# A change to a kernel

A Trainium2 kernel in raw Bass. Each change is traced through the code before it is run; then its result is given, and at the end why.

## The inputs

From the reference program:

~~~python
kernel_name = 'mk_vit_tower_d2_tok_img256_r4_e4b103'
~~~

The reference program's inputs, by name, type and shape:

~~~text
x: float32 [4, 3, 224, 224]
L0_tok_ln1_g: float32 [192]
L0_tok_ln1_b: float32 [192]
L0_tok_W1: float32 [192, 64]
L0_tok_b1: float32 [64]
L0_tok_ln2_g: float32 [64]
L0_tok_ln2_b: float32 [64]
L0_tok_Wp1: float32 [64, 64]
L0_tok_bp1: float32 [64]
L0_tok_lnp_g: float32 [64]
L0_tok_lnp_b: float32 [64]
L0_tok_Wp2: float32 [64, 64]
L0_tok_bp2: float32 [64]
L0_attn_wq: float32 [64, 64]
L0_attn_wk: float32 [64, 64]
L0_attn_wv: float32 [64, 64]
L0_attn_wa: float32 [64, 128]
L0_attn_wg: float32 [64, 64]
L0_attn_wo: float32 [64, 64]
L0_attn_gn_weight: float32 [64]
L0_attn_gn_bias: float32 [64]
L0_attn_bias: float32 [64]
L0_ffn_sW1: float32 [64, 64]
L0_ffn_sb1: float32 [64]
L0_ffn_sW2: float32 [64, 128]
L0_ffn_sb2: float32 [128]
L0_ffn_sW3: float32 [128, 64]
L0_ffn_sb3: float32 [64]
L0_ffn_eW1: float32 [4, 64, 128]
L0_ffn_eb1: float32 [4, 128]
L0_ffn_eW2: float32 [4, 128, 64]
L0_ffn_eb2: float32 [4, 64]
L0_ffn_eW3: float32 [4, 64, 64]
L0_ffn_eb3: float32 [4, 64]
L0_ffn_gW: float32 [64, 4]
L0_ffn_gb: float32 [4]
L1_attn_Q: float32 [8, 32, 64]
L1_attn_K: float32 [8, 32, 64]
L1_attn_VO: float32 [8, 64, 64]
L1_ffn_router_w: float32 [8, 64]
L1_ffn_w1: float32 [8, 64, 64]
L1_ffn_b1: float32 [8, 64]
L1_ffn_w2: float32 [8, 64, 64]
L1_ffn_b2: float32 [8, 64]
~~~

## The kernel

This version passes the check below. Parts that the changes do not touch are left out, as marked.

~~~python
from contextlib import ExitStack
import numpy as np
import concourse.bass as bass
from concourse import mybir
from concourse.alu_op_type import AluOpType as ALU
F32 = mybir.dt.float32
F32R = mybir.dt.float32r
ACT = mybir.ActivationFunctionType
AX = mybir.AxisListType
B, C, IMG, PS = 4, 3, 224, 8
NP = IMG // PS
TOK = NP * NP
HALF = TOK // 2
HCOL = NP // 2
D = 64
FEAT = C * PS * PS
KF = FEAT // 2
REP = 3
# ... lines 19 to 21 left out
HEADS, R = 8, 32
# ... lines 23 to 28 left out
GT = 98
NGT = HALF // GT
NQ = 2 * NGT
HROWS = 98
OJ, OC = 2, HCOL // 2
GROUPS = 7
class Tally:
# ... lines 36 to 40 left out
    def now(self):
        return self.reg + self.n
# ... lines 43 to 45 left out
    before = {t: t.n for t in per}
# ... lines 47 to 63 left out
TABLE_B = [("ident", 128), ("center", 128), ("mean", 128), ("router", R), ("mw1", PAIRS * 128),
# ... lines 65 to 74 left out
def build(nc, x, table_a, table_b, out):
    ctx = ExitStack()
    with ctx:
        def sem(name):
            return ctx.enter_context(nc.semaphore(name))
# ... lines 80 to 82 left out
        H = sb(ctx, "H", [128, B, HALF])
# ... lines 84 to 136 left out
        zi = sb(reg2, "zi", [GT, NQ])
        part = sb(reg2, "part", [GT, 3, NQ * D])
        acc = sb(reg2, "acc", [GT, 2, NQ * D])
        OUT = sb(reg2, "OUT", [GT, 2 * B, NQ * D])
# ... lines 141 to 158 left out
        P = ctx.enter_context(nc.psum_tensor("P", [128, 8, 512], F32))
        def bank(n, w=HALF):
            return P[:, n, 0:w]
        def A(name, rows=128):
            lo, hi = COLS_A[name]
            return wa[0:rows, lo:hi]
        def Bt(name, rows=128):
            lo, hi = COLS_B[name]
            return wb[0:rows, lo:hi]
        def col(name, n=0, rows=128):
            lo = COLS_A[name][0] + n
            return wa[0:rows, lo:lo + 1]
        def square_buf(S):
            return sqm if S == 5 else sq
        def rstd_buf(S):
            return rsm if S == 5 else rs
        TOK2, POOL3, GATE, MOE0, ATT, MOE1 = range(6)
        pixels_in, wa_in, wb_in = sem("pixels_in"), sem("wa_in"), sem("wb_in")
        xf_in = [sem(f"xf_in{b}") for b in range(B)]
        vec_step, act_step = sem("vec_step"), sem("act_step")
        split0, split1, high_done, w0_split, w1_split = sem("split0"), sem("split1"), sem("high_done"), sem("w0_split"), sem("w1_split")
        w1_full, w1_ready, wp1_full, wp1_ready = sem("w1_full"), sem("w1_ready"), sem("wp1_full"), sem("wp1_ready")
        eps_set, woy_ready, sel0_ready, sel1_ready = sem("eps_set"), sem("woy_ready"), sem("sel0_ready"), sem("sel1_ready")
        stats_ready, sd_ready, xn_ready = sem("stats_ready"), sem("sd_ready"), sem("xn_ready")
        turned, xT_ready, patch_full, t0_done = sem("turned"), sem("xT_ready"), sem("patch_full"), sem("t0_done")
        vo_full, vb_ready = sem("vo_full"), sem("vb_ready")
        squared_vec = sem("squared_vec")
        centred, squared, var_full, rstd_ready, normed = (sem("centred"), sem("squared"), sem("var_full"),
                                                          sem("rstd_ready"), sem("normed"))
        main_full, silu_ready, h0_ready = sem("main_full"), sem("silu_ready"), sem("h0_ready")
        h_ready = sem("h_ready")
        rows_cleared = sem("rows_cleared")
        logits_out, logits_turned = sem("logits_out"), sem("logits_turned")
        logits_full, expo_in, expo_out, gates_ready = (sem("logits_full"), sem("expo_in"), sem("expo_out"),
                                                       sem("gates_ready"))
        hid_full, hid_done = sem("hid_full"), sem("hid_done")
        wbc_full, wbc_done, moe_full = sem("wbc_full"), sem("wbc_done"), sem("moe_full")
        qk_full, qk_hi, qk_lo = sem("qk_full"), sem("qk_hi"), sem("qk_lo")
        xv_full, xv_done, slots_set = sem("xv_full"), sem("xv_done"), sem("slots_set")
        slot_in = [sem(f"slot_in{s}") for s in range(4)]
        value_in = [sem(f"value_in{s}") for s in range(4)]
        mrow_in = [sem(f"mrow_in{s}") for s in range(4)]
        rows_out = sem("rows_out")
        max_full, max_done, mhl_ready = sem("max_full"), sem("max_done"), sem("mhl_ready")
        turn_full, turn_done = sem("turn_full"), sem("turn_done")
        st_full, exp_done, av_done, ctx_done = sem("st_full"), sem("exp_done"), sem("av_done"), sem("ctx_done")
        proj_full, proj_done, block_done = sem("proj_full"), sem("proj_done"), sem("block_done")
        sums, grouped, summed, join_full = sem("sums"), sem("grouped"), sem("summed"), sem("join_full")
        stored = [sem(f"stored{b}") for b in range(B)]
# ... lines 208 to 213 stand in the diff
            for b in range(B + 1):
                if b >= 1:
                    for p in range(E0 // 2):
                        for h in range(2):
                            index["l2", b - 1, p, h] = n
                            n += 1
                    for h in range(2):
                        index["s2", b - 1, h] = n
                        n += 1
                    index["wT", b - 1] = n
                    n += 1
                if b < B:
                    index["s1", b] = n
                    n += 1
                    for e in range(E0):
                        for h in range(2):
                            index["l1", b, e, h] = n
                            n += 1
            base = n
            order = [("g1", c, p, h) for c in range(3) for p in range(PAIRS) for h in range(2)]
            order += [("wT1", b) for b in range(B)] + [("g1", 3, p, h) for p in range(PAIRS) for h in range(2)]
            order += [("out", b, part) for b in range(B) for part in range(2)]
            for n, key in enumerate(order):
                index[key] = base + n
            return index, base
        HID, HID1 = hid_index()
        def ring(k):
# ... lines 241 to 243 left out
        def wait_centred(engine, S, b):
            if S == TOK2:
                engine.wait_ge(t0_done, GROUPS)
            elif S == POOL3:
                engine.wait_ge(main_full, b + 1)
            else:
                engine.wait_ge(centred, 4 * (S - GATE) + b + 1)
        def bias_of(S):
            return biasc[:, S - POOL3:S - POOL3 + 1] if S in (POOL3, GATE, MOE0) else None
        def rows_bank(S, b):
            return bank(4 + b if S == MOE0 else b)
        def var_bank(S, b):
            return bank(b if S == MOE0 else 4 + b)
        @block.sync
        def _(sync):
# ... lines 259 to 264 left out
            for b in range(B):
                sync.wait_ge(normed, 4 * ATT + b + 1)
# ... lines 267 to 269 left out
            def fill_stacks(i, s):
                rows = slice(s * R, (s + 1) * R)
                for dst, src in ((Qs[0:R, s, :], QKH[rows, 0, i, :]), (Qs[R:2 * R, s, :], QKH[rows, 0, i, :]),
                                 (Qs[2 * R:3 * R, s, :], QKL[rows, 0, i, :]),
                                 (Ks[0:R, s, :], QKH[rows, 1, i, :]), (Ks[R:2 * R, s, :], QKL[rows, 1, i, :]),
                                 (Ks[2 * R:3 * R, s, :], QKH[rows, 1, i, :])):
# ... lines 276 to 311 left out
            rows = out.rearrange("b (k i h j cd) d -> b i k h j (cd d)", k=REP, i=NP, h=2, j=OJ)
            for b in range(B):
                sync.wait_ge(hid_done, HID["out", b, 1] + 1)
                for j in range(OJ):
                    for k in range(REP):
                        sync.dma_start(rows[b, :, k, :, j, :], OT[j * NP:(j + 1) * NP, b, :, :]).then_inc(stored[b], 16)
# ... lines 318 to 320 left out
        def _(scalar):
            scalar.dma_start(wa[:, 0:EARLY_A], table_a[:, 0:EARLY_A]).then_inc(wa_in, 16)
            steps = Tally()
# ... lines 324 to 330 left out
                                         bias=col("ln1_b", k, KF), scale=col("ln1_g", k, KF)).then_inc(xT_ready, 1)
            def tokens_out(g, p):
                scalar.wait_ge(patch_full, g + 1)
                nc.scalar.activation(
                    state.rearrange("p b (j i) -> p b j i", i=NP)[:, :, bass.ds(2 * g, 2), :].rearrange("p b j i -> p j b i"),
                    P[:, 4 + p, 0:2 * T].rearrange("p (j b i) -> p j b i", j=2, b=B), ACT.Identity,
                    bias=b1c[:, :]).then_inc(t0_done, 1)
            scalar.wait_ge(eps_set, 1)
            scalar.wait_ge(wa_in, 16)
            scalar.wait_ge(w1_ready, 1)
            deviations(0, 0)
            deviations(1, 1)
            turned_patches(0, 0)
            def cycle(g, p):
                deviations(g + 1, 1 - p)
                turned_patches(g, p)
                tokens_out(g - 1, 1 - p)
            def two(i):
                cycle(2 * i + 1, 1)
                cycle(2 * i + 2, 0)
            repeat(scalar, 0, 2, {}, two)
            cycle(5, 1)
            turned_patches(6, 0)
            tokens_out(5, 1)
            tokens_out(6, 0)
            def norm(S):
                for b in range(2):
# ... lines 358 to 379 stand in the diff
                    scalar.wait_ge(normed, 4 * S + b + 1)
                    for h in range(2):
                        nc.scalar.activation(xs[0:D, b, h * HALF:(h + 1) * HALF], xhat[h * D:(h + 1) * D, b, :], ACT.Copy)\
                          .then_inc(high_done, 1)
            high_parts(MOE0, xs0)
            def exponents(gate, n):
                src, dst = (gate.dif, gate.ex) if n == 0 else (gate.d21, gate.e21)
                nc.scalar.activation(dst, src, ACT.Exp).then_inc(expo_out, 1)
            def hidden(key, dst, func, bias=None, rows=128, width=HALF):
                k = HID[key]
                scalar.wait_ge(hid_full, k + 1)
                nc.scalar.activation(dst, P[0:rows, ring(k)[0], 0:width], func, **({} if bias is None else dict(bias=bias)))\
                  .then_inc(hid_done, 1)
            for b in range(B + 1):
                if b >= 1:
                    c = b - 1
                    if c >= 1:
                        scalar.wait_ge(moe_full, c)
                    if c == 0:
                        scalar.wait_ge(expo_in, 2)
                        exponents(gate0, 1)
                    for p in range(E0 // 2):
                        for h in range(2):
                            hidden(("l2", c, p, h), h2[:, p, h, :], ACT.Relu, col("eb2", p))
                    for h in range(2):
                        hidden(("s2", c, h), s2[:, h, :], ACT.Relu, col("sb2"))
                    hidden(("wT", c), wT0[:, :], ACT.Copy, rows=96)
# ... lines 407 to 416 left out
            norm(ATT)
            for b in range(B):
                for k in range(8):
                    qk, group, h = k // 4, k // 2 % 2, k % 2
                    scalar.wait_ge(qk_full, 8 * b + k + 1)
                    nc.scalar.activation(QKH[:, qk, 2 * b + group, h * HALF:(h + 1) * HALF], bank(4 + k % 4), ACT.Copy)\
# ... lines 423 to 433 left out
            def context_out(n, first):
# ... lines 435 to 437 left out
                nc.scalar.activation(CT[:, :], bank(6), ACT.Copy).then_inc(ctx_done, 1)
# ... lines 439 to 447 left out
            def group_out(i):
                scalar.wait_ge(sums, 3 * i + 3)
                nc.scalar.activation(OUT[:, i, :], acc[:, 0, :], ACT.Copy).then_inc(grouped, 1)
# ... lines 451 to 453 left out
            norm(MOE1)
            high_parts(MOE1, xs1)
# ... lines 456 to 464 left out
            def gelus(b):
                for p in range(PAIRS):
                    for h in range(2):
                        hidden(("g1", b, p, h), g1[:, b, p, h, :], ACT.Gelu, Bt("mb1")[:, p:p + 1])
            for b in range(3):
                gelus(b)
            for b in range(B):
                hidden(("wT1", b), wT1[:, b, :], ACT.Copy, rows=96)
# ... lines 473 to 477 left out
        def _(pool):
            def heads(i, first=False, final=False):
                for s, (dst, a, b_) in enumerate(((acc[:, 0, :], part[:, 0, :], part[:, 1, :]),
# ... lines 481 to 487 left out
                    nc.gpsimd.tensor_tensor(dst, a, b_, ALU.add).then_inc(sums, 1)
# ... lines 489 to 494 left out
        def _(pe):
            def mm(dst, lhsT, rhs, start=True, stop=True, **more):
                return nc.tensor.matmul(dst, lhsT, rhs, start=start, stop=stop, **more)
            pe.wait_ge(wa_in, 16)
            w1_t = A("w1_t", D)
            for k in range(2):
                mm(P[0:KF, 7, k * D:(k + 1) * D], w1_t[:, k * KF:(k + 1) * KF], A("c64", D))
            for h in range(2):
                last = mm(P[h * D:(h + 1) * D, 7, FEAT:FEAT + 1], A("c64", D), A("b1", D))
            last.then_inc(w1_full, 1)
            def turn(g, p):
                pe.wait_ge(xn_ready, g + 1)
                for q in range(4):
                    for k in range(2):
                        last = nc.tensor.transpose(P[0:KF, 2 * p + k, q * T:(q + 1) * T], xn[:, p, q, k * KF:(k + 1) * KF],
                                                   A("ident", T)[:, 0:T])
                last.then_inc(turned, 1)
            def project(g, p):
                pe.wait_ge(xT_ready, 2 * g + 2)
                for k in range(2):
                    for h in range(2):
                        last = mm(P[h * D:(h + 1) * D, 4 + p, 0:2 * T], w1c[:, k, :], xT[:, p, k, 2 * T * h:2 * T * (h + 1)],
                                  k == 0, k == 1)
                last.then_inc(patch_full, 1)
            turn(0, 0)
            pe.wait_ge(w1_ready, 1)
            def two(i):
                turn(2 * i + 1, 1)
                project(2 * i, 0)
                turn(2 * i + 2, 0)
# ... lines 525 to 541 stand in the diff
            last.then_inc(vo_full, 1)
            mm(P[:, 1, 0:128], A("wp1_t"), Bt("center"))
            mm(P[:, 2, 0:128], A("wp2_t"), Bt("center"))
            mm(P[:, 2, 128:256], A("wo_t"), Bt("center"))
            for n, name in enumerate(("bp1", "bp2", "abias")):
                last = mm(P[:, 1, 128 + n:129 + n], Bt("center"), col(name))
            last.then_inc(wp1_full, 1)
            norm(TOK2)
# ... lines 550 to 563 stand in the diff
            for b in range(B):
                pe.wait_ge(normed, 4 * GATE + b + 1)
                mm(bank(b), A("wg"), xhat[:, b, :]).then_inc(main_full, 1)
# ... lines 567 to 576 stand in the diff
            def logits(weights, gate, S):
                for b in range(B):
                    pe.wait_ge(normed, 4 * S + b + 1)
                    last = mm(P[b * R:(b + 1) * R, 4, 0:HALF], weights, xhat[:, b, :])
                last.then_inc(logits_full, 1)
                pe.wait_ge(logits_out, 1 + (S == MOE1))
                for ct in range(NGT):
                    last = nc.tensor.transpose(P[0:GT, 4, ct * 128:(ct + 1) * 128], gate.lt[:, ct * GT:(ct + 1) * GT], Bt("ident"))
                last.then_inc(logits_turned, 1)
            def bank_of(key, first):
                k = HID[key]
                n, size = ring(k)
                if k - size >= first:
                    pe.wait_ge(hid_done, k - size + 1)
                elif k < size:
                    pe.wait_ge(h_ready, k + 1)
                return n
            def gate_rows(key, wsp, b, first):
                n = bank_of(key, first)
                for ct in range(NGT):
                    last = nc.tensor.transpose(P[0:96, n, ct * GT:(ct + 1) * GT], wsp[:, ct * B + b, :].bitcast(F32),
                                               Bt("ident", GT)[:, 0:GT])
                last.then_inc(hid_full, 1)
            ew2 = A("ew2").rearrange("p (e n) -> p e n", e=E0)
            ew3 = A("ew3").rearrange("p (e n) -> p e n", e=E0 // 2)
            sw2 = A("sw2").rearrange("p (h n) -> p h n", h=2)
            def first_layer(b):
                mm(bank(bank_of(("s1", b), 0)), A("sw1"), xhat[:, b, :]).then_inc(hid_full, 1)
# ... lines 605 to 607 left out
                for e in range(E0):
                    for h in range(2):
                        n = bank_of(("l1", b, e, h), 0)
                        for part in range(2):
                            last = mm(bank(n), ew1r[:, part, e, :], xs0[:, b, h * HALF:(h + 1) * HALF], part == 0, part == 1)
                        last.then_inc(hid_full, 1)
            def broadcast_gate(sel, rows, n):
# ... lines 615 to 617 left out
                mm(bank(banks[(n - first) % len(banks)]), sel, rows).then_inc(wbc_full, 1)
            logits(A("gw"), gate0, MOE0)
            first_layer(0)
            for b in range(B):
                for p in range(E0 // 2):
                    pe.wait_ge(hid_done, HID["l1", b, 2 * p + 1, 1] + 1)
                    for h in range(2):
                        n = bank_of(("l2", b, p, h), 0)
                        for e in range(2):
                            last = mm(P[e * D:(e + 1) * D, n, 0:HALF], ew2[:, 2 * p + e, :], h1[:, 2 * p + e, h, :])
                        last.then_inc(hid_full, 1)
                pe.wait_ge(hid_done, HID["s1", b] + 1)
                for h in range(2):
                    mm(bank(bank_of(("s2", b, h), 0)), sw2[:, h, :], s1[:, :]).then_inc(hid_full, 1)
                if b == 0:
                    pe.wait_ge(gates_ready, 1)
                gate_rows(("wT", b), gate0.wsp, b, 0)
                if b + 1 < B:
                    first_layer(b + 1)
                pe.wait_ge(hid_done, HID["wT", b] + 1)
                if b == 0:
                    pe.wait_ge(sel0_ready, 1)
                for m in range(2):
                    broadcast_gate(sel0r[:, 0, m, :], wT0[:, :], E0 * b + m)
                if b >= 1:
                    pe.wait_ge(h_ready, B + b)
                for part in range(2):
                    mm(bank(7), eb3r[:, part, :], wT0[:, :], part == 0, False, skip_group_check=True)
                for h in range(2):
                    mm(P[h * D:(h + 1) * D, 7, 0:HALF], A("sw3"), s2[:, h, :], False, False, skip_group_check=True)
                for m in range(E0):
                    if m + 2 < E0:
                        broadcast_gate(sel0r[:, 1, m, :], wT0[:, :], E0 * b + m + 2)
                    pe.wait_ge(wbc_done, E0 * b + m + 1)
                    h = m % 2
# ... lines 653 to 662 stand in the diff
                    mm(bank(4 + k % 4), qk[:, k // 4, k // 2 % 2, k % 2, :], xhat[:, b, :]).then_inc(qk_full, 1)
                pe.wait_ge(xf_in[b], 32)
                for t in range(NT):
                    last = nc.tensor.transpose(P[0:T, b, t * D:(t + 1) * D], XF[:, b, t * T:(t + 1) * T],
                                               A("ident", D)[:, 0:D])
                last.then_inc(xv_full, 1)
            pe.wait_ge(xv_done, B)
            pe.wait_ge(qk_lo, 8 * B)
            def max_tile(i, s, t, c, lead=None):
                if t == 0 and c == 0:
                    pe.wait_ge(slot_in[s], 96 * (i + 1))
                if lead is None:
                    pe.wait_ge(max_done, 14 * (4 * i + s) + 2 * t + c - 1)
                    n = c
                else:
                    n = LEAD_BANKS[lead % 3]
                    if lead >= 3:
                        pe.wait_ge(max_done, lead - 2)
                mm(P[0:T, n, 0:HALF], Qs[0:96, s, t * T:(t + 1) * T], Ks[0:96, s, c * HALF:(c + 1) * HALF]).then_inc(max_full, 1)
            def max_turn(i, s):
                pe.wait_ge(mhl_ready, 4 * i + s + 1)
                nc.tensor.transpose(P[0:2 * NT, 7, 0:T], mhl[:, :].bitcast(F32), Bt("ident", T)[:, 0:T]).then_inc(turn_full, 1)
            def score_tile(i, s, u, p, first):
                k = 7 * (4 * i + s) + u
                if u == 0:
                    pe.wait_ge(mrow_in[s], 16 * (i + 1))
                if not first:
                    pe.wait_ge(exp_done, k - 1)
                for c in range(2):
                    last = mm(P[0:T, 2 + 2 * p + c, 0:HALF], Ks[:, s, u * T:(u + 1) * T], Qs[:, s, c * HALF:(c + 1) * HALF])
                last.then_inc(st_full, 1)
            def context_tile(i, s, u, p, first):
# ... lines 695 to 700 left out
                for h in range(2):
                    last = mm(P[h * D:(h + 1) * D, 6, 0:HALF], XVs[:, s, u * D:(u + 1) * D], PT[:, p, h * HALF:(h + 1) * HALF],
                              u == 0, u == NT - 1, skip_group_check=True)
                last.then_inc(av_done, 1)
            def head_out(i, s, first, bank1_used):
# ... lines 706 to 712 left out
                for k in range(NGT):
                    tokens = CT[:, k * GT:(k + 1) * GT]
                    if k < NGT - 1:
                        mm(P[0:GT, 7, 2 * k * W:2 * (k + 1) * W], tokens, VBs[:, s, :])
                mm(P[0:GT, 7, 6 * W:7 * W], tokens, VBs[:, s, 0:W])
                pe.wait_ge(max_done, bank1_used)
                mm(P[0:GT, 1, HALF:HALF + W], tokens, VBs[:, s, W:2 * W]).then_inc(proj_full, 1)
# ... lines 720 to 728 left out
                            max_tile(*tile, 0)
                        if u == TURN and not (final and s == 3):
                            if not (first and s < 2):
                                pe.wait_ge(proj_done, 4 * i + s - 1)
                            max_turn(i + (s == 3), (s + 1) % 4)
                        if not (first and step == 0):
                            before = step - 1
                            context_tile(i if before >= 0 else i - 1, before // 7 % 4, before % 7, before % 2,
                                         first and before < 7)
                        if u == 2 and not (first and s == 0):
                            used = 14 * (4 * tile[0] + tile[1]) + 2 * tile[2] if more else 14 * NH
                            head_out(i if s else i - 1, (s - 1) % 4, first and s == 1, used)
                        if more:
                            if u == 3 and not (first and s == 0):
                                pe.wait_ge(block_done, 4 * i + s)
                            max_tile(*tile, 1)
            for j in range(LEAD):
                if j == 8:
                    max_turn(0, 0)
                for c in range(2):
                    max_tile(0, j // 7, j % 7, c, 2 * j + c)
            four_heads(0, first=True)
            repeat(pe, 1, 7, {}, four_heads)
            four_heads(7, final=True)
            context_tile(7, 3, 6, 1, False)
            head_out(7, 3, False, 14 * NH)
            for b in range(B):
# ... lines 756 to 765 stand in the diff
                    pe.wait_ge(h_ready, 3 * B + b + 1)
                n = bank_of(("out", b, part), HID1)
                c0, c1 = OUT_PARTS[part]
                for c in range(c0, c1):
                    w = OJ * NP
                    last = nc.tensor.transpose(P[0:w, n, (c - c0) * 128:(c - c0 + 1) * 128], Y[:, b, c * w:(c + 1) * w], Bt("ident"))
                last.then_inc(hid_full, 1)
            def hidden_layer(b):
                pe.wait_ge(split1, 2 * b + 2)
                for p in range(PAIRS):
                    for h in range(2):
                        n = bank_of(("g1", b, p, h), HID1)
                        for part in range(2):
                            last = mm(bank(n), mw1r[:, part, p, :], xs1[:, b, h * HALF:(h + 1) * HALF], part == 0, part == 1)
                        last.then_inc(hid_full, 1)
            AHEAD = 2
            def gate_of(m):
                if m < B * E1:
                    if m % E1 == 0:
                        pe.wait_ge(hid_done, HID["wT1", m // E1] + 1)
                    broadcast_gate(sel1r[:, m // 2 % PAIRS, m % 2, :], wT1[:, m // E1, :], B * E0 + m)
            mw2 = Bt("mw2").rearrange("p (e n) -> p e n", e=PAIRS)
            pe.wait_ge(w1_split, 1)
            for b in range(3):
                hidden_layer(b)
            pe.wait_ge(gates_ready, 2)
            pe.wait_ge(sel1_ready, 1)
# ... lines 793 to 796 left out
            for b in range(B):
                sums = MOE1_BANKS[b % 2]
                if b >= 2:
                    pe.wait_ge(h_ready, 3 * B + b - 1)
                for part in range(2):
                    mm(bank(sums), mb2r[:, part, :], wT1[:, b, :], part == 0, False, skip_group_check=True)
                for e in range(2 * PAIRS):
# ... lines 804 to 808 left out
                    last = mm(P[h * D:(h + 1) * D, sums, 0:HALF], mw2[:, e // 2, :], g1[:, b, e // 2, h, :], False,
# ... lines 810 to 816 left out
        def _(vector):
            steps = Tally()
            def own():
                vector.wait_ge(vec_step, steps.now())
            nc.vector.memset(eps[:, :], EPS).then_inc(eps_set, 1)
            nc.vector.memset(VB[:, :, :], 0.0).then_inc(vec_step, steps.one())
# ... lines 823 to 825 left out
            def stats(g, p):
                for q in range(4):
                    nc.vector.bn_stats(bst[:, p, q, :], pixels(g, q)).then_inc(vec_step, steps.one())
# ... lines 829 to 832 left out
            def apply(g, p):
                vector.wait_ge(sd_ready, g + 1)
                nc.vector.reciprocal(ri[:, p, :], sd[:, p, :]).then_inc(vec_step, steps.one())
# ... lines 836 to 857 left out
            repeat(vector, 0, 2, {steps: 10}, two)
            cycle(5, 1)
            apply(6, 0)
            def split_weights(hi, lo, w):
                nc.vector.tensor_copy(hi, w).then_inc(vec_step, steps.one())
                own()
                return nc.vector.tensor_tensor(lo, w, hi.bitcast(F32), ALU.subtract)
            def norm(S, between=None):
                for b in range(2, B):
                    wait_centred(vector, S, b)
                    rows = state[:, b, :] if S == TOK2 else xhat[:, b, :]
                    if S != TOK2:
                        if bias_of(S) is not None:
                            nc.vector.tensor_scalar(rows, rows_bank(S, b), bias_of(S), None, ALU.add).then_inc(vec_step, steps.one())
                        else:
                            nc.vector.tensor_copy(rows, rows_bank(S, b)).then_inc(vec_step, steps.one())
                        own()
                    nc.vector.tensor_tensor(square_buf(S)[:, b, :], rows, rows, ALU.mult).then_inc(squared_vec, 1)
                if between is not None:
                    between()
                for b in range(B):
                    vector.wait_ge(rstd_ready, 4 * S + b + 1)
                    rstd = rstd_buf(S)[:, b, :]
                    if bias_of(S) is not None:
                        ins = nc.vector.scalar_tensor_tensor(xhat[:, b, :], rows_bank(S, b), bias_of(S), rstd, ALU.add, ALU.mult)
                    else:
                        ins = nc.vector.tensor_tensor(xhat[:, b, :], state[:, b, :] if S == TOK2 else rows_bank(S, b), rstd,
                                                      ALU.mult)
                    if S == TOK2:
                        ins.then_inc(vec_step, steps.one())
                        own()
                        ins = nc.vector.tensor_scalar(xhat[:, b, :], xhat[:, b, :], col("ln2_g"), col("ln2_b"), ALU.mult, ALU.add)
                    ins.then_inc(normed, 1)
            def first_operands():
# ... lines 892 to 903 left out
                nc.vector.tensor_scalar(ycol[:, :], col("gn_w"), 0.0, col("gn_b"), ALU.mult, ALU.add).then_inc(vec_step, steps.one())
# ... lines 905 to 909 left out
                nc.vector.memset(gate0.wsp[:, :, :].bitcast(F32), 0.0).then_inc(vec_step, steps.one())
                split_weights(eb3r[:, 0, :], eb3r[:, 1, :], A("eb3", 96))
                split_weights(ew1r[:, 0, :, :], ew1r[:, 1, :, :], A("ew1").rearrange("p (e n) -> p e n", e=E0)).then_inc(w0_split, 1)
            norm(TOK2, first_operands)
            norm(POOL3)
            def tokenizer_out():
                for b in range(B):
                    vector.wait_ge(main_full, B + b + 1)
                    nc.vector.tensor_scalar(H[:, b, :], bank(4 + b), col("bp2"), None, ALU.add).then_inc(h0_ready, 1)
            norm(GATE, tokenizer_out)
            norm(MOE0)
            def tt(o, a, b_, op):
                nc.vector.tensor_tensor(o, a, b_, op).then_inc(vec_step, steps.one())
                own()
            def reduce(o, a, op):
                nc.vector.tensor_reduce(o, a, AX.X, op).then_inc(vec_step, steps.one())
                own()
            def low_part(xs, split, b):
                for h in range(2):
                    vector.wait_ge(high_done, (8 if xs is xs1 else 0) + 2 * b + h + 1)
# ... lines 930 to 932 left out
            def copy_logits(gate, n):
                vector.wait_ge(logits_full, n)
                nc.vector.tensor_copy(gate.lt[:, :], bank(4)).then_inc(logits_out, 1)
            def gating(gate, E, bias, idx, pair_softmax, asked, meanwhile):
                N = B * NGT * 2
                wide = [GT, N, E]
# ... lines 939 to 941 left out
                lg = P[0:GT, 4, 0:N // 2 * R].rearrange("p (n x) -> p n x", x=R)[:, :, 0:2 * E]
                if bias is None:
                    nc.vector.tensor_copy(gate.a.rearrange("p (n h) e -> p n (h e)", h=2), lg).then_inc(vec_step, steps.one())
                    own()
                else:
                    tt(gate.a.rearrange("p (n h) e -> p n (h e)", h=2), lg, bias.unsqueeze(1).broadcast_to([GT, N // 2, 2 * E]), ALU.add)
# ... lines 948 to 951 left out
                reduce(gate.m[:, :], gate.ex, ALU.add)
                nc.vector.reciprocal(gate.m[:, :], gate.m[:, :]).then_inc(vec_step, steps.one())
# ... lines 954 to 958 left out
                for r, s in zip(best, chosen):
# ... lines 960 to 964 left out
                    if r is best[0]:
                        nc.vector.scalar_tensor_tensor(gate.a[:, :, :], s, -2.0, probs, ALU.mult, ALU.add)\
                          .then_inc(vec_step, steps.one())
                        own()
                        probs = gate.a[:, :, :]
                if pair_softmax:
# ... lines 971 to 973 left out
                    nc.vector.tensor_scalar(gate.m[:, :], gate.e21, 1.0, None, ALU.add).then_inc(vec_step, steps.one())
                    own()
                    nc.vector.reciprocal(gate.v1[:, :], gate.m[:, :]).then_inc(vec_step, steps.one())
                    own()
                    tt(gate.v2[:, :], gate.e21, gate.v1[:, :], ALU.mult)
                else:
                    tt(gate.m[:, :], gate.v1[:, :], gate.v2[:, :], ALU.add)
                    nc.vector.tensor_scalar(gate.m[:, :], gate.m[:, :], 1e-12, None, ALU.max).then_inc(vec_step, steps.one())
                    own()
                    nc.vector.reciprocal(gate.m[:, :], gate.m[:, :]).then_inc(vec_step, steps.one())
# ... lines 984 to 988 left out
                tt(gate.p[:, :, :], gate.s1[:, :, :], gate.s2[:, :, :], ALU.add)
                w = gate.p.rearrange("p (n h) e -> p n (h e)", h=2)
                if gate is gate1:
                    vector.wait_ge(rows_cleared, 1)
                hi, lo = gate.wsp[:, :, 0:2 * E], gate.wsp[:, :, 32:32 + 2 * E]
                nc.vector.tensor_copy(hi, w).then_inc(vec_step, steps.one())
# ... lines 995 to 998 left out
            for b in range(B):
                vector.wait_ge(main_full, 3 * B + b + 1)
                nc.vector.scalar_tensor_tensor(H[:, b, :], bank(b), col("abias"), H[:, b, :], ALU.add, ALU.add)\
                  .then_inc(h_ready, 1)
            gating(gate0, E0, A("gb", GT), A("idx0", GT), True, {"logits": 1, "exp": 1},
                   lambda n: low_part(xs0, split0, n + 1))
            low_part(xs0, split0, 3)
            def times_gate(n, buf):
                vector.wait_ge(wbc_full, n + 1)
                first, banks = wbc_banks(n)
                nc.vector.tensor_tensor(buf, bank(banks[(n - first) % len(banks)]), buf, ALU.mult).then_inc(wbc_done, 1)
            for b in range(B):
# ... lines 1011 to 1013 left out
                nc.vector.scalar_tensor_tensor(H[:, b, :], bank(7), col("sb3"), H[:, b, :], ALU.add, ALU.add)\
                  .then_inc(h_ready, 1)
            norm(ATT)
            for n in range(8 * B):
# ... lines 1018 to 1020 left out
                nc.vector.tensor_tensor(QKL[cols], bank(4 + k % 4), QKH[cols].bitcast(F32), ALU.subtract).then_inc(qk_lo, 1)
            vector.wait_ge(xv_done, B)
            nc.vector.memset(Ks[96:98, :, :].bitcast(F32), 1.0).then_inc(slots_set, 1)
            def row_max(i, s, t, c, n=None):
                vector.wait_ge(max_full, 14 * (4 * i + s) + 2 * t + c + 1)
                nc.vector.tensor_reduce(mx[:, s % 2, c, t:t + 1], bank(c if n is None else n)[0:T, :], AX.X, ALU.max)\
                  .then_inc(max_done, 1)
            def minus_max(i, s, part_):
                if part_ == 0:
                    vector.wait_ge(max_done, 14 * (4 * i + s) + 14)
                    nc.vector.tensor_tensor(mxf[:, :], mx[:, s % 2, 0, :], mx[:, s % 2, 1, :], ALU.max).then_inc(vec_step, steps.one())
                elif part_ == 1:
                    own()
                    nc.vector.tensor_scalar(mhl[:, 0:NT], mxf[:, :], -1.0, None, ALU.mult).then_inc(vec_step, steps.one())
# ... lines 1035 to 1041 left out
            def divide_block(i, s, tile, first=False):
                if tile is None:
# ... lines 1044 to 1046 left out
                nc.vector.reciprocal(zi[:, NQ - 1:NQ], P[0:GT, 1, HALF + D:HALF + D + 1]).then_inc(vec_step, steps.one())
# ... lines 1048 to 1052 left out
                nc.vector.tensor_scalar(part[:, s % 3, (NQ - 1) * D:NQ * D], P[0:GT, 1, HALF:HALF + D], zi[:, NQ - 1:NQ], None,
                                        ALU.mult).then_inc(block_done, 1)
            def divide(i, s):
                got = P[0:GT, 7, 0:(NQ - 1) * (D + 1)].rearrange("p (t d) -> p t d", d=D + 1)
                nc.vector.reciprocal(zi[:, 0:NQ - 1], got[:, :, D]).then_inc(vec_step, steps.one())
                own()
                nc.vector.tensor_tensor(part[:, s % 3, 0:(NQ - 1) * D].rearrange("p (t d) -> p t d", d=D), got[:, :, 0:D],
                                        zi[:, 0:NQ - 1].unsqueeze(2).broadcast_to([GT, NQ - 1, D]), ALU.mult).then_inc(proj_done, 1)
            def image_sum(b):
                vector.wait_ge(grouped, 2 * b + 2)
                nc.vector.tensor_tensor(OUT[:, 2 * b, :], OUT[:, 2 * b, :], OUT[:, 2 * b + 1, :], ALU.add).then_inc(summed, 1)
# ... lines 1064 to 1079 left out
                        if u == 2 and not (first and s == 0):
                            divide_block(*done, tile if more else None, first)
                        if u == 3 and not (first and s == 0):
                            divide(*done)
                        if more:
                            row_max(*tile, 1)
                        if ahead % 7 == 6 and not (final and ahead >= 28):
                            minus_max(tile[0], tile[1], 0)
                        if ahead % 7 == 0 and not (final and ahead >= 29):
                            minus_max(*before, 2)
            for j in range(LEAD):
                if j in (7, 14):
                    for part_ in range(3):
                        minus_max(0, j // 7 - 1, part_)
                if j == 8:
                    max_rows(0, 0)
                for c in range(2):
                    row_max(0, j // 7, j % 7, c, LEAD_BANKS[(2 * j + c) % 3])
            four_heads(0, first=True)
            repeat(vector, 1, 7, {steps: 4 * 4}, four_heads)
            four_heads(7, final=True)
            vector.wait_ge(grouped, 2 * B - 1)
            vector.wait_ge(sums, 3 * (2 * B - 1) + 2)
            nc.vector.tensor_tensor(OUT[:, 2 * B - 1, :], OUT[:, 2 * B - 2, :], acc[:, 1, :], ALU.add).then_inc(vec_step, steps.one())
            divide_block(7, 3, None)
            divide(7, 3)
            vector.wait_ge(proj_done, NH)
# ... lines 1107 to 1113 stand in the diff
                split_weights(mb2r[:, 0, :], mb2r[:, 1, :], Bt("mb2", 96))
                split_weights(mw1r[:, 0, :, :], mw1r[:, 1, :, :], Bt("mw1").rearrange("p (e n) -> p e n", e=PAIRS))\
                  .then_inc(w1_split, 1)
            norm(MOE1, operands)
            low_part(xs1, split1, 0)
            copy_logits(gate1, 2)
            low_part(xs1, split1, 1)
            gating(gate1, E1, None, Bt("idx1", GT), False, {"logits": 2, "exp": 3}, lambda n: low_part(xs1, split1, 2))
            low_part(xs1, split1, 3)
            def block_sum(b):
                vector.wait_ge(moe_full, B + b + 1)
                tt(xhat[:, b, :], bank(MOE1_BANKS[b % 2]), xhat[:, b, :], ALU.add)
                def view(tile, order):
                    return tile[:, b, :].rearrange(order, c=OC, j=OJ)
                nc.vector.tensor_tensor(view(Y, "p (c j i) -> p c j i"), view(xhat, "p (j c i) -> p c j i"),
                                        view(H, "p (j c i) -> p c j i"), ALU.add).then_inc(h_ready, 1)
            for b in range(B):
                if b == 3:
                    vector.wait_ge(hid_done, HID["g1", 3, PAIRS - 1, 1] + 1)
                for e in range(E1):
                    times_gate(B * E0 + E1 * b + e, g1[:, b, e // 2, e % 2, :])
                    if b >= 1 and e == 1:
                        block_sum(b - 1)
            block_sum(B - 1)
class Gate:
    def __init__(self, tile, E):
        N = B * NGT * 2
        wide = {n: tile(f"gate{E}_{n}", [GT, N, E]) for n in ("a", "dif", "ex", "p", "s1", "s2")}
        flat = {n: tile(f"gate{E}_{n}", [GT, N]) for n in ("m", "v1", "v2", "d21", "e21")}
# ... lines 1143 to 1147 left out
        self.wsp = tile(f"gate{E}_wsp", [GT, B * NGT, 96], F32R)
def kernel(**inputs):
# ... lines 1150 to 1205 left out
    common = {"ident": eye, "center": diag(np.eye(D, dtype=np.float32) - ones), "mean": diag(ones)}
    table_a = table(COLS_A, WIDTH_A, {"ident": eye,
        "w1_t": features(tok["W1"]).transpose(2, 1, 0), "c64": common["center"][0:D, 0:D], "wp1_t": diag(tok["Wp1"].T), "wp2_t": diag(tok["Wp2"].T), "wo_t": diag(gate["wo"].T), "wp2": diag(tok["Wp2"]),
# ... lines 1209 to 1233 left out
~~~

## The check

Each version is built for the chip and then run in the instruction-level simulator with its race detector on. The run must end, and the outputs must be finite and agree with the reference within bounds. A version can fail by a data race, a semaphore race, a deadlock, NaN or inf, wrong values, a read of memory that it has not written, or a refusal by the build. The simulator fills memory that was never written with NaN and refuses most reads of bytes that still belong to an earlier tile.

## Change 1, to the kernel above

~~~diff
--- before.py
+++ after.py
@@ -208,6 +208,7 @@
         block = ctx.enter_context(nc.Block())
         LEAD_BANKS = (0, 1, 6)
         MOE1_BANKS = (7, 3)
+        LN_EXP, SILU = "natural_log_exp_and_others", "silu_and_others"
         OUT_PARTS = ((0, 4), (4, OC))
         def hid_index():
             index, n = {}, 0
@@ -358,22 +359,33 @@
                     wait_centred(scalar, S, b)
                     nc.scalar.activation(square_buf(S)[:, b, :], state[:, b, :] if S == TOK2 else rows_bank(S, b), ACT.Square,
                                          **({} if bias_of(S) is None else dict(bias=bias_of(S)))).then_inc(squared, 1)
-                for b in range(B):
+                logs = steps.now()
+                def log_of(b):
                     scalar.wait_ge(var_full, 4 * S + b + 1)
                     nc.scalar.activation(rstd_buf(S)[:, b, :], var_bank(S, b), ACT.Ln, bias=eps[:, :]).then_inc(act_step, steps.one())
-                for b in range(B):
-                    scalar.wait_ge(act_step, steps.now() - (B - 1 - b))
+                def rstd_of(b):
+                    scalar.wait_ge(act_step, logs + b + 1)
                     nc.scalar.activation(rstd_buf(S)[:, b, :], rstd_buf(S)[:, b, :], ACT.Exp, scale=-0.5).then_inc(rstd_ready, 1)
+                log_of(0)
+                for b in range(1, B):
+                    log_of(b)
+                    rstd_of(b - 1)
+                rstd_of(B - 1)
+            nc.scalar.preload_act_table_set(LN_EXP)
             norm(TOK2)
             norm(POOL3)
+            nc.scalar.preload_act_table_set(SILU)
             for b in range(B):
                 scalar.wait_ge(normed, 4 * POOL3 + b + 1)
                 nc.scalar.activation(act[:, b, :], xhat[:, b, :], ACT.Silu, bias=col("lnp_b"), scale=col("lnp_g"))\
                   .then_inc(silu_ready, 1)
+            nc.scalar.preload_act_table_set(LN_EXP)
             norm(GATE)
+            nc.scalar.preload_act_table_set(SILU)
             for b in range(B):
                 scalar.wait_ge(main_full, 2 * B + b + 1)
                 nc.scalar.activation(state[:, b, :], bank(b), ACT.Silu).then_inc(silu_ready, 1)
+            nc.scalar.preload_act_table_set(LN_EXP)
             norm(MOE0)
             def high_parts(S, xs):
                 for b in range(B):
@@ -525,17 +537,24 @@
                 project(2 * i + 1, 1)
             repeat(pe, 0, 3, {}, two)
             project(6, 0)
-            def norm(S, source=None, count=None):
-                if source is not None:
-                    for b in range(B):
-                        pe.wait_ge(source, count(b))
-                        mm(bank(b), Bt("center"), H[:, b, :]).then_inc(centred, 1)
+            def variance(S, b):
+                if b < 2:
+                    pe.wait_ge(squared, 2 * S + b + 1)
+                else:
+                    pe.wait_ge(squared_vec, 2 * S + b - 1)
+                mm(var_bank(S, b), Bt("mean"), square_buf(S)[:, b, :]).then_inc(var_full, 1)
+            def norm(S, rows=None):
                 for b in range(B):
-                    if b < 2:
-                        pe.wait_ge(squared, 2 * S + b + 1)
-                    else:
-                        pe.wait_ge(squared_vec, 2 * S + b - 1)
-                    mm(var_bank(S, b), Bt("mean"), square_buf(S)[:, b, :]).then_inc(var_full, 1)
+                    if rows is not None:
+                        rows(b)
+                    if b >= 1:
+                        variance(S, b - 1)
+                variance(S, B - 1)
+            def centre(count):
+                def rows(b):
+                    pe.wait_ge(h_ready, count(b))
+                    mm(bank(b), Bt("center"), H[:, b, :]).then_inc(centred, 1)
+                return rows
             pe.wait_ge(wb_in, 32)
             for h in range(2):
                 last = mm(P[h * D:(h + 1) * D, 0, 0:HEADS * D], A("fold", D), A("vo", D))
@@ -550,14 +569,14 @@
             pe.wait_ge(vb_ready, 1)
             pe.wait_ge(wp1_ready, 1)
             pe.wait_ge(woy_ready, 1)
-            for b in range(B):
+            def pool_rows(b):
                 pe.wait_ge(normed, 4 * TOK2 + b + 1)
                 mm(bank(b), wp1c[:, :], xhat[:, b, :]).then_inc(main_full, 1)
-            norm(POOL3)
-            for b in range(B):
+            def token_rows(b):
                 pe.wait_ge(silu_ready, b + 1)
                 mm(bank(b), wp2c[:, :], act[:, b, :]).then_inc(centred, 1)
-            norm(GATE)
+            norm(POOL3, pool_rows)
+            norm(GATE, token_rows)
             for b in range(B):
                 pe.wait_ge(act_step, 4 * GATE + b + 1)
                 mm(bank(4 + b), A("wp2"), act[:, b, :]).then_inc(main_full, 1)
@@ -567,10 +586,10 @@
             for b in range(B):
                 pe.wait_ge(h0_ready, b + 1)
                 mm(bank(4 + b), Bt("center"), H[:, b, :], True, False)
-            for b in range(B):
+            def gated_rows(b):
                 pe.wait_ge(silu_ready, B + b + 1)
                 mm(bank(4 + b), woyc[:, :], state[:, b, :], False, True).then_inc(centred, 1)
-            norm(MOE0)
+            norm(MOE0, gated_rows)
             for b in range(B):
                 pe.wait_ge(act_step, 4 * MOE0 + b + 1)
                 mm(bank(b), woy[:, :], state[:, b, :]).then_inc(main_full, 1)
@@ -653,10 +672,12 @@
                     last = mm(P[h * D:(h + 1) * D, 7, 0:HALF], ew3[:, m // 2, :], h2[:, m // 2, h, :], False,
                               m // 2 == E0 // 2 - 1, skip_group_check=True)
                 last.then_inc(moe_full, 1)
-            norm(ATT, h_ready, lambda b: B + b + 1)
+            norm(ATT, centre(lambda b: B + b + 1))
             qk = A("qk").rearrange("p (q g h n) -> p q g h n", q=2, g=2, h=2)
             for b in range(B):
                 pe.wait_ge(normed, 4 * ATT + b + 1)
+                if b == 0:
+                    pe.wait_ge(act_step, 4 * ATT + B)
                 for k in range(8):
                     if 8 * b + k >= 4:
                         pe.wait_ge(qk_lo, 8 * b + k - 3)
@@ -756,10 +777,10 @@
                 pe.wait_ge(summed, b + 1)
                 for k in range(NGT):
                     for h in range(2):
-                        last = mm(P[h * D:(h + 1) * D, 2 + b, k * GT:(k + 1) * GT], OUT[:, 2 * b, (2 * k + h) * D:(2 * k + h + 1) * D],
+                        last = mm(P[h * D:(h + 1) * D, 4 + b, k * GT:(k + 1) * GT], OUT[:, 2 * b, (2 * k + h) * D:(2 * k + h + 1) * D],
                                   Bt("ident", GT)[:, 0:GT])
                 last.then_inc(join_full, 1)
-            norm(MOE1, h_ready, lambda b: 2 * B + b + 1)
+            norm(MOE1, centre(lambda b: 2 * B + b + 1))
             logits(Bt("router"), gate1, MOE1)
             def turn_out(b, part):
                 if part == 0:
@@ -1107,7 +1128,7 @@
             nc.vector.tensor_tensor(OUT[:, 2 * B - 2, :], OUT[:, 2 * B - 1, :], part[:, 0, :], ALU.add).then_inc(summed, 1)
             for b in range(B):
                 vector.wait_ge(join_full, b + 1)
-                nc.vector.tensor_tensor(H[:, b, :], bank(2 + b), H[:, b, :], ALU.add).then_inc(h_ready, 1)
+                nc.vector.tensor_tensor(H[:, b, :], bank(4 + b), H[:, b, :], ALU.add).then_inc(h_ready, 1)
             def operands():
                 nc.vector.tensor_copy(sel1r[:, :, :, :], Bt("sel1", 96).rearrange("p (e h n) -> p e h n", e=PAIRS, h=2))\
                   .then_inc(sel1_ready, 1)
~~~

### Trace

1. The hunks in order.
- Hunk 1 adds the set names `LN_EXP` and `SILU`.
- Hunk 2, ScalarE `norm`: Ln and Exp are interleaved as `log_of(b)`, `rstd_of(b-1)`, with the wait `act_step >= logs + b + 1`. Five `preload_act_table_set` calls are added.
- Hunk 3, PE `norm`: becomes `rows(b)` followed by `variance(S, b-1)`. `centre` holds the old H rows.
- Hunks 4 and 5: `pool_rows`, `token_rows` and `gated_rows` are folded into `norm`.
- Hunk 6: ATT uses `centre`, and a wait `act_step >= 4*ATT + B` comes before the first qk matmul.
- Hunk 7: the join moves from banks 2..5 to 4..7, and MOE1 uses `centre`.
- Hunk 8: VectorE reads the join from `bank(4 + b)`.

2. ScalarE counts. `logs = steps.now()` is taken after the two squares, which increment `squared` only. If it is n0, `log_of(0)` brings `act_step` to n0+1, `log_of(1)` to n0+2, and `rstd_of(0)` waits for n0+1. The last, `rstd_of(3)`, waits for n0+4. Each wait covers the Ln that wrote its own `rs[:, b]`. The PE line `act_step, 4 * GATE + b + 1` implies four Lns per norm with nothing before them, so GATE gives 9..12, MOE0 13..16 and ATT 17..20. The printed increments are all from ScalarE, whose queue the Trainium skill's PSUM page calls strict FIFO, so no foreign increment meets these waits. The in-place Exp is ordered.

3. What did the old order give for free? All four Lns came before the first Exp, so `normed` for b=0 implied every variance bank had been read. Now `normed` b=0 implies Ln 0, and possibly only Ln 1 besides. The places that reuse variance banks are therefore checked singly.
- POOL3 after TOK2, bank 4+b: variance b waits for squares b, which follow `main_full` b+1, which follows `normed` of TOK2 b+1, hence Ln b.
- GATE after POOL3: the chain is `centred` b+1, `silu_ready` b+1, `normed` b+1. Same index.
- After GATE, `bank(4 + b)` waits for `act_step` 9+b, exactly Ln b. After MOE0, `bank(b)` waits for 13+b.
- After ATT, qk with k=0..3 writes banks 4..7 at once under b=0. Here `normed` alone would leave banks 6 and 7 exposed; the new wait for 20 covers all four Lns.
- After MOE1, `logits` writes only bank 4 for b=0..3 and first waits for `normed` 21, hence Ln 0. Its b=3 wait covers the rest before the ring is used.
The lost order is closed everywhere.

4. PE POOL3 by hand: rows 0 (`normed` 1), rows 1 (`normed` 2), variance 0 (`squared` 3), rows 2 (`normed` 3), variance 1 (`squared` 4), rows 3, variance 2 (`squared_vec` 3), variance 3 (`squared_vec` 4). Can variance 0 block rows 2 in a cycle? Square 0 needs only `main_full` 1. VectorE finishes all TOK2 `normed` before its POOL3 squares, and those need `main_full` 3 and 4, both issued before variance 2. No cycle.

5. GATE: rows b needs `silu_ready` b+1, and ScalarE finishes all four Silus before its GATE squares. Those Silus need only POOL3's `normed`. Variance 0 needs `squared` 5, met after `centred` 1. VectorE's `tokenizer_out` needs `main_full` 5..8, which PE issues after Ln GATE b; these Lns do not wait for VectorE's `normed`. Closed.

6. MOE0: rows sit in banks 4..7, variance in banks 0..3. Variance 0 overwrites bank 0, the wg output that Silu 0 reads; `gated_rows(0)` already waited for `silu_ready` 5. Generally variance b follows rows b, which waited for `silu_ready` B+b+1. The groups opened with `True, False` are in banks 4+b, so variance starts in banks 0..3 clear none of their bits under the skill's zero-region rule (one bank by the written quadrants). Squares 0 and 1 wait for `centred` 5 and 6. Closed.

7. ATT: `centre` waits for `h_ready` B+b+1. Variance 0 now writes bank 4 after only `h_ready` 7, while VectorE may still add bank 7 for b=3. Are banks 4..6 still being read by the MoE? PE has already waited for `hid_done` through `HID["wT", 3] + 1`, the last index below `base`, and for `wbc_done` through E0*3+E0. So the ring and gate banks are drained. Bank 7 is written by variance 3 only, after rows 3 waited for `h_ready` 8, VectorE's last bank 7 read. Closed.

8. Join banks. Banks 4 and 5 were score banks for p=1; the last `context_tile(7, 3, 6, 1, False)` consumes PT slot 1, made by exp from those banks. Its wait stands in omitted lines, but the PT dependency requires it. Bank 6 was read by `context_out` into CT, and `head_out(7, 3, ...)` multiplies by CT before the joins; its `ctx_done` wait is omitted too, and likewise required for CT. Bank 7 holds the last projection: join 3 needs `summed` 4, and the printed final sum comes after `divide(7, 3)` and `wait_ge(proj_done, NH)`. With `image_sum` for images 0..2 this final one is the fourth. Closed for bank 7.

9. Join against MOE1. Centre 0 to bank 0 waits for `h_ready` 9. Variance 0 to bank 4 follows `h_ready` 10, after VectorE read banks 4 and 5. Variance 3 to bank 7 follows `h_ready` 12. VectorE reads `bank(4 + b)`, matching the producer. Had the join stayed in 2..5, variance 0 in bank 4 would have met the unread image 2; the move answers that. Centre 1 in bank 1 follows `divide_block(7, 3, None)` in VectorE's stream.

10. Buffers: `rs[:, b]` of the next norm is written after variance b, which derives from the previous `normed` at the same b. `sq[:, b]` has the same chain. MOE1 counts: `squared` 11 and 12, `squared_vec` 11 and 12, `centred` 13..16. `squared` and `squared_vec` agree with six norms of two each, `centred` with the four norms from GATE on, of four each.

11. The preloads: no operand or buffer is involved. The skill lists `natural_log_exp_and_others` with both Exp and Ln; the Trainium skill does not list a `silu_and_others` set, nor the call. Square, between preload and Ln, is a one-ULP function, but the skill does not name it among the fillers of this set. A wrong name would be refused at the build; nothing printed shows that it is wrong.

12. No race, cycle or wrong count was found. The riskiest new access is qk's write to banks 6 and 7 while Ln 2 and 3 of ATT may be pending; `pe.wait_ge(act_step, 4 * ATT + B)` closes it. The remaining doubt is the preload call and the omitted waits around the last head. The forecast is a pass.

Verdict before the run: it passes the check (chance of passing: 83 in 100).

### Result

The version passed the check.

## Why change 1 passed

A near version failed with a data race:

~~~text
PsumBankConflict: PSUM bank conflict (core 0): PE WRITE(P) and the earlier Activation READ(P) both use PSUM bank 6, partitions 0-31, and nothing orders them: the earlier instruction is Activation instruction #157 and engine PE is only synchronized with Activation instructions through #156.
Prior Instruction I-899 : ACT Activation wait:S[var_full]>=19 out=[dt.float32@rs_set+784:[[1568, 128], [1, 392]]] in=[dt.float32@P_set+3072:[[4096, 128], [1, 392]], dt.float32@eps_set:[[1, 128], [1, 1]], 1, 0] func=ActivationFunctionType.Ln  update:S[act_step]++1
[cut]
~~~

From that version to this one:

~~~diff
--- before.py
+++ after.py
@@ -677,4 +677,6 @@
             for b in range(B):
                 pe.wait_ge(normed, 4 * ATT + b + 1)
+                if b == 0:
+                    pe.wait_ge(act_step, 4 * ATT + B)
                 for k in range(8):
                     if 8 * b + k >= 4:
@@ -776,5 +778,5 @@
                 for k in range(NGT):
                     for h in range(2):
-                        last = mm(P[h * D:(h + 1) * D, 2 + b, k * GT:(k + 1) * GT], OUT[:, 2 * b, (2 * k + h) * D:(2 * k + h + 1) * D],
+                        last = mm(P[h * D:(h + 1) * D, 4 + b, k * GT:(k + 1) * GT], OUT[:, 2 * b, (2 * k + h) * D:(2 * k + h + 1) * D],
                                   Bt("ident", GT)[:, 0:GT])
                 last.then_inc(join_full, 1)
@@ -1127,5 +1129,5 @@
             for b in range(B):
                 vector.wait_ge(join_full, b + 1)
-                nc.vector.tensor_tensor(H[:, b, :], bank(2 + b), H[:, b, :], ALU.add).then_inc(h_ready, 1)
+                nc.vector.tensor_tensor(H[:, b, :], bank(4 + b), H[:, b, :], ALU.add).then_inc(h_ready, 1)
             def operands():
                 nc.vector.tensor_copy(sel1r[:, :, :, :], Bt("sel1", 96).rearrange("p (e h n) -> p e h n", e=PAIRS, h=2))\
~~~

The change interleaves each Ln with the previous image's Exp. In the earlier order, all four Lns preceded the first Exp, so `normed` for image 0 implied that every variance bank had been read. That free order is gone.

It breaks most easily after `norm(ATT)`. Variance b sits in `bank(4 + b)`, while the first qk matmuls write `bank(4 + k % 4)`, banks 4 to 7, with no `qk_lo` wait for k = 0..3. `normed` 17 covers only what ScalarE did up to Exp 0. `pe.wait_ge(act_step, 4 * ATT + B)`, that is 20, covers all four ATT Lns.

The near version lacked that line; it also kept the join in banks 2 to 5, which do not include the bank 6 of the message. Its message names an Ln waiting for `var_full` 19, which is ATT image 2 (4*4 + 2 + 1). It reads P at 3072 = 6*512, so bank 6. PE was synchronized only through Activation #156 and the Ln is #157. In `log_of(2)` after `rstd_of(0)`, that is exactly the next instruction. The PE write is cut off; it is likely the k = 2 qk matmul.

The rule is in the message: two engines on one bank and quadrant must be ordered. The PSUM skill page agrees and reports a hardware collision error for such overlaps on trn2.

The trace in hindsight. Step 3 decided the case: it named the order lost by interleaving and found that `normed` alone "would leave banks 6 and 7 exposed". The near run confirms bank 6; its message does not report on bank 7, and it does not test the join move of step 9. The value 20 recounts as 4*4 + 4.

Step 8 rests on left-out lines for the exp and `ctx_done` waits and for `image_sum` on images 0..2. Step 11 left `silu_and_others` and the preload call open. The pass settles these for the build and the simulator; the chip was not run.

To carry over. When a loop of PSUM reads is interleaved with the loop that signals from it, recheck each later writer of those banks: a signal for image 0 no longer proves that the reads for images 2 and 3 are done.
